# A change to a kernel

A Trainium2 kernel in Tile. Each change is traced through the code before it is run; then its result is given, and at the end why.

## The inputs

From the reference program:

~~~python
kernel_name = 'mk_flamingo_gated_d2_seqx_r4_c6ae40'
~~~

The reference program's inputs, by name, type and shape:

~~~text
x: float32 [16, 128, 512]
ctx_512: float32 [16, 128, 128]
g_xattn: float32 [2]
g_ffn: float32 [2]
L0_xattn_Wq: float32 [2048, 512]
L0_xattn_w_kc_q: float32 [16, 128, 384]
L0_xattn_w_kc_kv: float32 [16, 128, 128]
L0_xattn_W_qr: float32 [16, 384, 64]
L0_xattn_W_kr: float32 [16, 128, 64]
L0_xattn_Wo: float32 [512, 2048]
L0_ffn_Wr: float32 [512, 8]
L0_ffn_br: float32 [8]
L0_ffn_W1: float32 [512, 2048]
L0_ffn_b1: float32 [2048]
L0_ffn_W2: float32 [2048, 512]
L0_ffn_b2: float32 [512]
L0_ffn_A1: float32 [8, 16, 512]
L0_ffn_B1: float32 [8, 2048, 16]
L0_ffn_A2: float32 [8, 16, 2048]
L0_ffn_B2: float32 [8, 512, 16]
L1_xattn_Wq: float32 [512, 512]
L1_xattn_Wkv_expand: float32 [1024, 128]
L1_xattn_Wout: float32 [512, 512]
L1_ffn_U: float32 [8, 512, 64]
L1_ffn_V: float32 [8, 64, 512]
L1_ffn_W1: float32 [512, 512]
L1_ffn_b1: float32 [512]
L1_ffn_W2: float32 [512, 8]
L1_ffn_b2: float32 [8]
~~~

## The kernel

This version passes the check below. Parts that the changes do not touch are left out, as marked.

~~~python
from contextlib import ExitStack
import concourse.bass as bass
import concourse.tile as tile
from concourse import mybir
from concourse.bass import ts
from concourse.masks import make_causal_mask, make_identity
from concourse._compat import with_exitstack
F32 = mybir.dt.float32
AF = mybir.ActivationFunctionType
ALU = mybir.AluOpType
AX = mybir.AxisListType
PSUM = bass.MemoryType.PSUM
P = 128
NB = 16
D = 512
ND = D // P
GB = 4
NG = NB // GB
GT = GB * P
H = 16
NPAIR = H // 2
R = 64
QC = 3
FF = 2048
NF = FF // P
E = 8
ER = 16
# ... lines 28 to 33 stand in the diff
@with_exitstack
# ... lines 35 to 41 stand in the diff
    m_vT, m_uT, m_w1, m_b1, m_w2, m_b2,
    out,
):
    nc = tc.nc
    const = ctx.enter_context(tc.tile_pool(name="const", bufs=1))
    xp = ctx.enter_context(tc.tile_pool(name="xp", bufs=1))
    wp = ctx.enter_context(tc.tile_pool(name="wp", bufs=1))
    lnp = ctx.enter_context(tc.tile_pool(name="lnp", bufs=2))
    ps_mm = ctx.enter_context(tc.tile_pool(name="ps_mm", bufs=4, space=PSUM))
    ps_tr = ctx.enter_context(tc.tile_pool(name="ps_tr", bufs=2, space=PSUM))
    ps_acc = ctx.enter_context(tc.tile_pool(name="ps_acc", bufs=2, space=PSUM))
    def mm_tile(name):
        return ps_mm.tile([P, 512], F32, tag="mm", name=name)
    def tr_tile(name):
        return ps_tr.tile([P, 512], F32, tag="tr", name=name)
    def acc_tile(name):
        return ps_acc.tile([P, 512], F32, tag="acc", name=name)
    flip = [0]
    def evacuate(dst, src):
        flip[0] ^= 1
        if flip[0]:
            nc.vector.tensor_copy(dst, src)
        else:
            nc.scalar.copy(dst, src)
    ident = const.tile([P, P], F32, name="ident")
    make_identity(nc, ident)
    causal = const.tile([P, P], F32, name="causal")
    make_causal_mask(nc, causal, mask_val=MASKED)
    eps_t = const.tile([P, 1], F32, name="eps_t")
    nc.gpsimd.memset(eps_t, EPS)
    order = const.tile([P, E], F32, name="order")
    for e in range(E):
        nc.gpsimd.memset(order[:, e : e + 1], float(E - e))
    xt = []
    for b in range(NB):
        t = xp.tile([P, D], F32, tag=f"x{b}", name=f"x{b}")
        xt.append(t)
# ... lines 79 to 94 stand in the diff
        n = f"{layer}_{g}"
        xnT = lnp.tile([P, ND, GT], F32, tag="xnT", name=f"xnT_{n}", bufs=1)
        mv = lnp.tile([P, GB, 2], F32, tag="mv", name=f"mv_{n}")
        for i in range(GB):
            st = lnp.tile([P, 6], F32, tag="st", name=f"st_{n}_{i}")
            nc.vector.bn_stats(st, xt[g * GB + i])
            nc.vector.bn_aggr(mv[:, i, :], st)
        rstd = lnp.tile([P, GB], F32, tag="rstd", name=f"rstd_{n}")
        nc.scalar.activation(rstd, mv[:, :, 1], AF.Sqrt, bias=eps_t)
        nc.vector.reciprocal(rstd, rstd)
        for i in range(GB):
            xn = lnp.tile([P, D], F32, tag="xn", name=f"xn_{n}_{i}")
            nc.vector.tensor_scalar(
                xn, xt[g * GB + i], mv[:, i, 0:1], rstd[:, i : i + 1],
                ALU.subtract, ALU.mult,
            )
            tr = tr_tile(f"xtr_{n}_{i}")
            for c in range(ND):
# ... lines 113 to 118 stand in the diff
        nmx = small.tile([P, 4], F32, tag="nmx", name=f"nmx_{n}")
        nc.vector.tensor_reduce(
            nmx, src.rearrange("p (i l) -> p i l", l=P), AX.X, ALU.max, negate=True
        )
        den = small.tile([P, 4], F32, tag="den", name=f"den_{n}")
        for i in range(4):
            nc.scalar.activation(
                dst[:, ts(i, P)], src[:, ts(i, P)], AF.Exp,
                bias=nmx[:, i : i + 1], accum_out=den[:, i : i + 1],
            )
        rden = small.tile([P, 4], F32, tag="rden", name=f"rden_{n}")
        nc.vector.reciprocal(rden, den)
        d3 = dst.rearrange("p (i l) -> p i l", l=P)
        nc.gpsimd.tensor_tensor(
# ... lines 133 to 138 stand in the diff
                out=kv, in_=kvc[g * GB : (g + 1) * GB].rearrange("b l d -> l b d")
            )
            return kv
        def rope(g, kv):
            kvr = ap.tile([P, GB, P], F32, tag="kvr", name=f"kvr_{g}", bufs=1)
            rot = ap.tile([P, GB, P], F32, tag="e", name=f"rot_{g}", bufs=3)
            half = P // 2
            cos_b = cos_sb.unsqueeze(1).to_broadcast([P, GB, P])
            nc.gpsimd.tensor_tensor(kvr, kv, cos_b, ALU.mult)
            for lo, hi in ((0, half), (half, 0)):
                nc.gpsimd.tensor_tensor(
                    rot[:, :, lo : lo + half], kv[:, :, hi : hi + half],
                    sin_sb[:, lo : lo + half].unsqueeze(1).to_broadcast([P, GB, half]),
                    ALU.mult,
                )
            nc.gpsimd.tensor_tensor(
                kvr[:, :, :half], kvr[:, :, :half], rot[:, :, :half], ALU.subtract
            )
            nc.gpsimd.tensor_tensor(
                kvr[:, :, half:], kvr[:, :, half:], rot[:, :, half:], ALU.add
            )
            tr = tr_tile(f"kvtr_{g}")
            for i in range(GB):
                nc.tensor.transpose(tr[:, ts(i, P)], kvr[:, i, :], ident)
            kvT = ap.tile([P, GT], F32, tag="kv", name=f"kvT_{g}", bufs=1)
            evacuate(kvT, tr)
            return kvr, kvT
        def key(g, p, kvT):
            k_ps = mm_tile(f"k_ps{g}_{p}")
            nc.tensor.matmul(k_ps, wkr_sb[:, ts(p, P)], kvT, start=True, stop=True)
            k_p = ap.tile([P, GT], F32, tag=f"k{p}", name=f"k_{g}_{p}", bufs=1)
            evacuate(k_p, k_ps)
            return k_p
        def query(g, p, xnT):
            q_ps = mm_tile(f"q_ps{g}_{p}")
            for c in range(ND):
                nc.tensor.matmul(
                    q_ps, fq[:, c, ts(p, P)], xnT[:, c, :],
                    start=(c == 0), stop=(c == ND - 1),
                )
            q_p = ap.tile([P, GT], F32, tag=f"q{p}", name=f"q_{g}_{p}", bufs=1)
            evacuate(q_p, q_ps)
# ... lines 181 to 183 left out
        with tc.tile_pool(name="fold", bufs=3, side="right") as fp:
            kv_0 = load_kv(0)
            for b in range(GB):
                nc.scalar.dma_start(out=xt[b], in_=x[b])
            loaded = []
            def load_pair(p):
                wq_p = fp.tile([P, 2, D], F32, tag="wq", name=f"wq_{p}")
                wcq_p = fp.tile([P, 2, QC, P], F32, tag="wcq", name=f"wcq_{p}")
                wqr_p = fp.tile([P, 2, QC, R], F32, tag="wqr", name=f"wqr_{p}")
                hs = slice(2 * p, 2 * p + 2)
                nc.sync.dma_start(
                    out=wcq_p, in_=wcqT[hs].rearrange("h (p c) k -> p h c k", c=QC)
                )
                nc.sync.dma_start(
                    out=wqr_p, in_=wqr[hs].rearrange("h (p c) r -> p h c r", c=QC)
# ... lines 199 to 203 left out
                loaded.append((wq_p, wcq_p, wqr_p))
            load_pair(0)
            nc.scalar.dma_start(out=cos_sb, in_=cos_t)
            nc.scalar.dma_start(out=sin_sb, in_=sin_t)
            nc.scalar.dma_start(out=wkr_sb, in_=wkr)
            nc.scalar.dma_start(out=gates[:, 0:2], in_=g_x.partition_broadcast(P))
            nc.scalar.dma_start(out=gates[:, 2:4], in_=g_f.partition_broadcast(P))
            nc.scalar.activation(gates, gates, AF.Tanh)
            def fold_first(p):
                _, wcq_p, wqr_p = loaded[p]
                m_sb = fp.tile([P, 2, R], F32, tag="m", name=f"m_{p}")
                for j in range(2):
                    m_ps = mm_tile(f"m_ps{p}_{j}")
# ... lines 217 to 221 left out
                    nc.vector.tensor_copy(m_sb[:, j, :], m_ps[:, ts(j, R)])
                return m_sb
            def fold_second(p, m_sb):
                wq_p = loaded[p][0]
                for j in range(2):
                    f_ps = mm_tile(f"f_ps{p}_{j}")
                    for c in range(ND):
                        nc.tensor.matmul(
                            f_ps[:, ts(c, P)], wq_p[:, j, ts(c, P)], m_sb,
                            start=True, stop=True,
                        )
                    nc.scalar.copy(
                        fq[:, :, ts(2 * p + j, R)],
                        f_ps.rearrange("p (c r) -> p c r", r=P)[:, :, ts(j, R)],
# ... lines 236 to 238 left out
            m_next = fold_first(0)
            kvr_0, kvT_0 = rope(0, kv_0)
            for p in range(NPAIR):
                m_now = m_next
                if p + 3 < NPAIR:
                    load_pair(p + 3)
                if p + 1 < NPAIR:
                    m_next = fold_first(p + 1)
                fold_second(p, m_now)
                k_0.append(key(0, p, kvT_0))
                if p == 0:
                    xnT_0 = layernorm_T("a0", 0)
                q_0.append(query(0, p, xnT_0))
            for p in range(NPAIR):
                wckv_p = fp.tile([P, 2, P], F32, tag="wckv", name=f"wckv_{p}", bufs=4)
                nc.sync.dma_start(
                    out=wckv_p, in_=wckv[2 * p : 2 * p + 2].rearrange("h k d -> k h d")
                )
                wo_p = fp.tile([P, 2, D], F32, tag="wo", name=f"wo_{p}", bufs=4)
                nc.sync.dma_start(
                    out=wo_p,
                    in_=woT[2 * p * P : (2 * p + 2) * P, :].rearrange("(h p) d -> p h d", p=P),
                )
                for j in range(2):
                    o_ps = mm_tile(f"o_ps{p}_{j}")
                    nc.tensor.matmul(
                        o_ps, wckv_p[:, j, :], wo_p[:, j, :], start=True, stop=True
                    )
# ... lines 267 to 273 stand in the diff
        nc.sync.dma_start(out=a1_sb, in_=f_a1T.rearrange("(c p) r -> p c r", p=P))
        b1_sb = wf.tile([P, FF], F32, name="b1_sb")
        nc.sync.dma_start(out=b1_sb, in_=f_b1T)
        a2_sb = wf.tile([P, NF, E * ER], F32, name="a2_sb")
        nc.sync.dma_start(out=a2_sb, in_=f_a2T.rearrange("(c p) r -> p c r", p=P))
        b2_sb = wf.tile([P, D], F32, name="b2_sb")
        nc.sync.dma_start(out=b2_sb, in_=f_b2T)
# ... lines 281 to 288 stand in the diff
            if g == 0:
                kvr, k_r, q_r = kvr_0, k_0, q_0
            else:
                kvr, kvT = rope(g, load_kv(g))
                xnT = layernorm_T("a0", g)
                k_r, q_r = [], []
                for p in range(NPAIR):
                    k_r.append(key(g, p, kvT))
                    q_r.append(query(g, p, xnT))
            def attend(i, hf):
                scores = [mm_tile(f"s_ps{g}_{i}_{hf}_{j}") for j in range(2)]
                for n in range(4):
                    p = 4 * hf + n
                    for j in range(2):
                        rows = slice(j * R, (j + 1) * R)
                        nc.tensor.matmul(
                            scores[j][:, ts(n, P)],
                            q_r[p][rows, ts(i, P)], k_r[p][rows, ts(i, P)],
                            start=True, stop=True,
                        )
                es = []
                for j in range(2):
                    n = f"{g}_{i}_{hf}_{j}"
                    e = ap.tile([P, 4 * P], F32, tag="e", name=f"e_{n}", bufs=3)
                    exp_normalised(sp, scores[j], e, f"a0_{n}")
                    es.append(e)
                return es
            def gather(i, hf, es):
                cx = []
                for j in range(2):
                    n = f"{g}_{i}_{hf}_{j}"
                    tr = tr_tile(f"etr_{n}")
                    for m in range(4):
                        nc.tensor.transpose(tr[:, ts(m, P)], es[j][:, ts(m, P)], ident)
                    eT = ap.tile([P, 4 * P], F32, tag="eT", name=f"eT_{n}")
                    evacuate(eT, tr)
                    c_ps = acc_tile(f"c_ps{n}")
                    nc.tensor.matmul(c_ps, kvr[:, i, :], eT, start=True, stop=True)
                    c_sb = ap.tile(
                        [P, 4 * P], F32, tag=f"c{hf}{j}", name=f"c_{n}", bufs=1
                    )
                    evacuate(c_sb, c_ps)
                    cx.append(c_sb)
                return cx
            steps = [(i, hf) for i in range(GB) for hf in range(2)]
            ahead, cx = attend(*steps[0]), {}
            for s, (i, hf) in enumerate(steps):
                now = ahead
                if s + 1 < len(steps):
                    ahead = attend(*steps[s + 1])
                cx[hf] = gather(i, hf, now)
                if hf == 0:
                    continue
                o_ps = mm_tile(f"y_ps{g}_{i}")
                for h in range(H):
                    nc.tensor.matmul(
                        o_ps, cx[h // 8][h % 2][:, ts(h % 8 // 2, P)], fo[:, h, :],
                        start=(h == 0), stop=(h == H - 1),
                    )
                residual(g * GB + i, o_ps, gate_x[0])
    w2_sb = wp.tile([P, NF, D], F32, tag="w32a", name="w2_sb")
    for s in range(2):
        rows = slice(s * FF // 2, (s + 1) * FF // 2)
        nc.sync.dma_start(
            out=w2_sb[:, s * NF // 2 : (s + 1) * NF // 2, :],
            in_=f_w2[rows].rearrange("(c p) d -> p c d", p=P),
        )
    aqo_sb = wp.tile([P, 2 * ND, D], F32, tag="w16", name="aqo_sb")
    nc.sync.dma_start(out=aqo_sb[:, :ND, :], in_=a_wqT.rearrange("(c p) d -> p c d", p=P))
    nc.sync.dma_start(out=aqo_sb[:, ND:, :], in_=a_woT.rearrange("(c p) d -> p c d", p=P))
    akv_sb = wp.tile([P, 2 * D], F32, tag="w4", name="akv_sb")
    nc.sync.dma_start(out=akv_sb, in_=a_wkvT)
    with tc.tile_pool(name="f0", bufs=1) as fp, tc.tile_pool(name="f0t", bufs=4) as tp, \
            tc.tile_pool(name="f0s", bufs=1) as sp:
        for g in range(NG):
            xnT = layernorm_T("f0", g)
            r_ps = mm_tile(f"r_ps{g}")
            for i in range(GB):
                for c in range(ND):
                    nc.tensor.matmul(
                        r_ps[:, ts(i, E)], xnT[:, c, ts(i, P)], wr_sb[:, c, :],
                        start=(c == 0), stop=(c == ND - 1),
                    )
            def small(name, w=E):
                shape = [P, GB, w] if w > 1 else [P, GB]
                return sp.tile(shape, F32, tag=name, name=f"{name}_{g}")
            def per_token(v):
                return v.unsqueeze(2).to_broadcast([P, GB, E])
            pr = small("pr")
            nc.vector.tensor_tensor(
                pr, r_ps[:, : GB * E].rearrange("p (i e) -> p i e", e=E),
                br_sb.unsqueeze(1).to_broadcast([P, GB, E]), ALU.add,
# ... lines 381 to 383 left out
            nc.vector.tensor_tensor(pr, pr, per_token(top), ALU.subtract)
            nc.scalar.activation(pr, pr, AF.Exp)
            tot = small("tot", 1)
            nc.vector.tensor_reduce(tot, pr, AX.X, ALU.add)
            nc.vector.reciprocal(tot, tot)
            nc.vector.tensor_tensor(pr, pr, per_token(tot), ALU.mult)
            w_k, sel_k = [], []
            for k in range(2):
# ... lines 392 to 395 left out
                nc.vector.tensor_tensor(
                    sel, sel, order.unsqueeze(1).to_broadcast([P, GB, E]), ALU.mult
# ... lines 398 to 401 left out
                if k == 0:
                    nc.vector.scalar_tensor_tensor(pr, sel, -4.0, pr, ALU.mult, ALU.add)
                w_k.append(w)
                sel_k.append(sel)
            wsum = small("wsum", 1)
            nc.vector.tensor_tensor(wsum, w_k[0], w_k[1], ALU.add)
            selT, wT = [], []
            for k in range(2):
                for what, dst in (("sel", selT), ("w", wT)):
                    wide = tp.tile([P, GB * E, ER], F32, tag="t", name=f"{what}x_{g}_{k}")
                    if what == "sel":
                        src = sel_k[k].rearrange("p i e -> p (i e)")
                        nc.gpsimd.tensor_copy(
                            wide, src.unsqueeze(2).to_broadcast([P, GB * E, ER])
                        )
                    else:
                        nc.gpsimd.tensor_copy(
                            wide.rearrange("p (i e) r -> p i (e r)", e=E),
                            w_k[k].unsqueeze(2).to_broadcast([P, GB, P]),
                        )
                    wide = wide.rearrange("p (i e) r -> p i (e r)", e=E)
                    tr = tr_tile(f"{what}tr_{g}_{k}")
                    for i in range(GB):
                        nc.tensor.transpose(tr[:, ts(i, P)], wide[:, i, :], ident)
                    t = fp.tile([P, GT], F32, tag=f"{what}T{k}", name=f"{what}T_{g}_{k}")
                    evacuate(t, tr)
                    dst.append(t)
            t_ps = mm_tile(f"t_ps{g}")
            for c in range(ND):
                nc.tensor.matmul(
                    t_ps, a1_sb[:, c, :], xnT[:, c, :], start=(c == 0), stop=(c == ND - 1)
                )
            t1 = []
            for k in range(2):
                t = fp.tile([P, GT], F32, tag=f"t1_{k}", name=f"t1_{g}_{k}")
                nc.vector.scalar_tensor_tensor(
                    t, t_ps, LORA_SCALE, selT[k], ALU.mult, ALU.mult
                )
                t1.append(t)
            t2_ps = [acc_tile(f"t2_ps{g}_{k}") for k in range(2)]
            mix = []
            def up(f):
                h_ps = mm_tile(f"h_ps{g}_{f}")
                for c in range(ND):
                    nc.tensor.matmul(
                        h_ps, w1_sb[:, c, ts(f, P)], xnT[:, c, :],
                        start=(c == 0), stop=(c == ND - 1),
                    )
                base = tp.tile([P, GT], F32, tag="t", name=f"base_{g}_{f}")
                nc.scalar.activation(
                    base, h_ps, AF.Identity, bias=bias1_sb[:, f : f + 1]
                )
                act = []
                for k in range(2):
                    l_ps = mm_tile(f"l_ps{g}_{f}_{k}")
                    nc.tensor.matmul(
                        l_ps, b1_sb[:, ts(f, P)], t1[k], start=True, stop=True
                    )
                    a = tp.tile([P, GT], F32, tag="t", name=f"a_{g}_{f}_{k}")
                    nc.vector.tensor_tensor(a, l_ps, base, ALU.add)
                    nc.scalar.activation(a, a, AF.Gelu_apprx_tanh)
                    nc.vector.tensor_tensor(a, a, wT[k], ALU.mult)
                    act.append(a)
                m = fp.tile([P, GT], F32, tag=f"mix{f}", name=f"mix_{g}_{f}")
                nc.gpsimd.tensor_tensor(m, act[0], act[1], ALU.add)
                mix.append(m)
                return act
            def adapt(f, act):
                for k in range(2):
                    nc.tensor.matmul(
                        t2_ps[k], a2_sb[:, f, :], act[k],
                        start=(f == 0), stop=(f == NF - 1),
                    )
            for f in range(NF):
                adapt(f, up(f))
            t2 = []
            for k in range(2):
                t = tp.tile([P, GT], F32, tag="t", name=f"t2_{g}_{k}")
                nc.vector.scalar_tensor_tensor(
                    t, t2_ps[k], LORA_SCALE, selT[k], ALU.mult, ALU.mult
                )
                t2.append(t)
            nc.gpsimd.tensor_tensor(t2[0], t2[0], t2[1], ALU.add)
            for i in range(GB):
                y_ps = mm_tile(f"fy_ps{g}_{i}")
                for f in range(NF):
                    nc.tensor.matmul(
                        y_ps, mix[f][:, ts(i, P)], w2_sb[:, f, :],
                        start=(f == 0), stop=False,
                    )
                nc.tensor.matmul(
                    y_ps, t2[0][:, ts(i, P)], b2_sb, start=False, stop=True
                )
                y = tp.tile([P, D], F32, tag="t", name=f"fy_{g}_{i}")
                nc.vector.scalar_tensor_tensor(
# ... lines 497 to 659 stand in the diff
        np.float32(10000.0), np.arange(0, P, 2, dtype=np.float32) / np.float32(P)
    )
    freqs = np.arange(P, dtype=np.float32)[:, None] * inv.astype(np.float32)[None, :]
    sin = np.repeat(np.sin(freqs), 2, axis=-1).astype(np.float32)
    cos = np.repeat(np.cos(freqs), 2, axis=-1).astype(np.float32)
    return sin, cos
def kernel(**inputs):
    import numpy as np
    import concourse.bacc as bacc
    from concourse.bass_utils import run_bass_kernel_spmd as run
    a = {k: np.asarray(v) for k, v in inputs.items()}
    sin, cos = _rope_tables()
# ... lines 672 to 677 stand in the diff
        "wcqT": a["L0_xattn_w_kc_q"].transpose(0, 2, 1),
        "wqr": a["L0_xattn_W_qr"],
        "wckv": a["L0_xattn_w_kc_kv"],
        "woT": a["L0_xattn_Wo"].T,
        "wkr": a["L0_xattn_W_kr"].transpose(1, 0, 2).reshape(P, H * R),
        "sin_t": sin,
        "cos_t": cos,
        "f_wr": a["L0_ffn_Wr"],
        "f_br": a["L0_ffn_br"],
        "f_w1": a["L0_ffn_W1"],
        "f_b1": a["L0_ffn_b1"],
        "f_w2": a["L0_ffn_W2"],
        "f_b2": a["L0_ffn_b2"],
        "f_a1T": a["L0_ffn_A1"].reshape(E * ER, D).T,
        "f_b1T": a["L0_ffn_B1"].transpose(0, 2, 1).reshape(E * ER, FF),
        "f_a2T": a["L0_ffn_A2"].reshape(E * ER, FF).T,
        "f_b2T": a["L0_ffn_B2"].transpose(0, 2, 1).reshape(E * ER, D),
        "a_wqT": a["L1_xattn_Wq"].T,
        "a_wkvT": a["L1_xattn_Wkv_expand"].T,
        "a_woT": a["L1_xattn_Wout"].T,
        "m_vT": a["L1_ffn_V"].reshape(K2 * R2, D).T,
        "m_uT": a["L1_ffn_U"].transpose(0, 2, 1).reshape(K2 * R2, D),
        "m_w1": a["L1_ffn_W1"],
        "m_b1": a["L1_ffn_b1"],
        "m_w2": a["L1_ffn_W2"],
        "m_b2": a["L1_ffn_b2"],
    }
    nc = bacc.Bacc("TRN2", target_bir_lowering=False, num_devices=1)
    sent, aps = {}, []
    for name, v in arrays.items():
        v = np.ascontiguousarray(v)
        sent[f"in_{name}"] = v
        aps.append(
            nc.dram_tensor(
# ... lines 712 to 714 left out
    aps.append(nc.dram_tensor("out_0", (NB, P, D), F32, kind="ExternalOutput").ap())
# ... lines 716 to 719 left out
~~~

## The check

Each version is built for the chip and then run in the instruction-level simulator with its race detector on. The run must end, and the outputs must be finite and agree with the reference within bounds. A version can fail by a data race, a semaphore race, a deadlock, NaN or inf, wrong values, a read of memory that it has not written, or a refusal by the build. The simulator fills memory that was never written with NaN and refuses most reads of bytes that still belong to an earlier tile. Tile gives a tile its slot at its first write; tiles of one tag take their slots in the order in which the code first writes them, while other ready work may be reordered; a deadlock over slots is found when the kernel is built. The race detector takes semaphore waits and drains, with what follows from them, as order. Queue order serves between TensorE's matmuls and transposes, except in the row-tile case below; on another engine it does not order a compute instruction's write after an earlier compute instruction's read, whatever the distance. It also counts as data races, when nothing orders them, two engines on one PSUM bank and 32-partition quadrant, reads included; two matmuls from different row tiles of one tiling mode into one bank and quadrant; and two Pool instructions in which different Q7 cores both read or both write the same 16 partitions, the cores being counted from each operand's start partition. A wait on an engine's compute instruction covers its earlier compute instructions. Most reads of SBUF or PSUM bytes last written under another tensor's name are refused, padding included.

## Change 1, to the kernel above

~~~diff
--- before.py
+++ after.py
@@ -28,6 +28,9 @@
 LORA_SCALE = 2.0
 HD = 32
 K2 = 8
+BK = 32
+NK = P // BK
+AHEAD = 2
 R2 = 64
 EPS = 1e-5
 MASKED = -3.4028234663852886e38
@@ -35,7 +38,7 @@
 def kernel_body(
     ctx: ExitStack,
     tc: tile.TileContext,
-    x, kvc, g_x, g_f,
+    x, kvc, kvcT, g_x, g_f,
     wq, wcqT, wqr, wckv, woT, wkr, sin_t, cos_t,
     f_wr, f_br, f_w1, f_b1, f_w2, f_b2, f_a1T, f_b1T, f_a2T, f_b2T,
     a_wqT, a_wkvT, a_woT,
@@ -79,16 +82,14 @@
     gates = const.tile([P, 4], F32, name="gates")
     gate_x = [gates[:, i : i + 1] for i in range(2)]
     gate_f = [gates[:, 2 + i : 3 + i] for i in range(2)]
-    cos_sb = const.tile([P, P], F32, name="cos_sb")
-    sin_sb = const.tile([P, P], F32, name="sin_sb")
     wkr_sb = wp.tile([P, H * R], F32, tag="w4", name="wkr_sb")
     fq = wp.tile([P, ND, H * R], F32, tag="w16", name="fq")
     fo = wp.tile([P, H, D], F32, tag="w32a", name="fo")
     wr_sb = const.tile([P, ND, E], F32, name="wr_sb")
     br_sb = const.tile([P, E], F32, name="br_sb")
     bias1_sb = const.tile([P, NF], F32, name="bias1_sb")
-    bias2_sb = const.tile([P, D], F32, name="bias2_sb")
-    mw2_sb = const.tile([P, ND, K2], F32, name="mw2_sb")
+    mw2_sb = const.tile([P, ND, BK], F32, name="mw2_sb")
+    nc.gpsimd.memset(mw2_sb, 0.0)
     mb1_sb = const.tile([P, ND], F32, name="mb1_sb")
     mb2_sb = const.tile([P, K2], F32, name="mb2_sb")
     def layernorm_T(layer, g):
@@ -113,6 +114,10 @@
                 nc.tensor.transpose(tr[:, ts(c, P)], xn[:, ts(c, P)], ident)
             evacuate(xnT[:, :, ts(i, P)], tr.rearrange("p (c t) -> p c t", t=P))
         return xnT
+    def matmul(*args, **kw):
+        tc.keep_in_program_order(nc.tensor.matmul(*args, **kw))
+    def transpose(*args):
+        tc.keep_in_program_order(nc.tensor.transpose(*args))
     def residual(b, ps, gate):
         nc.vector.scalar_tensor_tensor(xt[b], ps, gate, xt[b], ALU.mult, ALU.add)
     def exp_normalised(small, src, dst, n):
@@ -133,6 +138,8 @@
             d3, d3, rden.unsqueeze(2).to_broadcast([P, 4, P]), ALU.mult
         )
     with tc.tile_pool(name="a0", bufs=2) as ap, tc.tile_pool(name="a0s", bufs=3) as sp:
+        cos_sb = ap.tile([P, P], F32, name="cos_sb", bufs=1)
+        sin_sb = ap.tile([P, P], F32, name="sin_sb", bufs=1)
         def load_kv(g):
             kv = ap.tile([P, GB, P], F32, tag="kv", name=f"kv_{g}", bufs=1)
             nc.sync.dma_start(
@@ -267,7 +274,8 @@
                     evacuate(fo[:, 2 * p + j, :], o_ps)
         for b in range(GB, NB):
             nc.scalar.dma_start(out=xt[b], in_=x[b])
-        wf = ctx.enter_context(tc.tile_pool(name="wf", bufs=1, side="right"))
+        wf_pool = tc.tile_pool(name="wf", bufs=1, side="right")
+        wf = wf_pool.__enter__()
         w1_sb = wf.tile([P, ND, FF], F32, tag="w1_sb", name="w1_sb")
         nc.sync.dma_start(out=w1_sb, in_=f_w1.rearrange("(c p) f -> p c f", p=P))
         a1_sb = wf.tile([P, ND, E * ER], F32, name="a1_sb")
@@ -281,8 +289,9 @@
         nc.sync.dma_start(out=wr_sb, in_=f_wr.rearrange("(c p) e -> p c e", p=P))
         nc.sync.dma_start(out=br_sb, in_=f_br.partition_broadcast(P))
         nc.sync.dma_start(out=bias1_sb, in_=f_b1.rearrange("(c p) -> p c", p=P))
+        bias2_sb = wf.tile([P, D], F32, name="bias2_sb")
         nc.sync.dma_start(out=bias2_sb, in_=f_b2.partition_broadcast(P))
-        nc.sync.dma_start(out=mw2_sb, in_=m_w2.rearrange("(c p) e -> p c e", p=P))
+        nc.sync.dma_start(out=mw2_sb[:, :, :K2], in_=m_w2.rearrange("(c p) e -> p c e", p=P))
         nc.sync.dma_start(out=mb1_sb, in_=m_b1.rearrange("(c p) -> p c", p=P))
         nc.sync.dma_start(out=mb2_sb, in_=m_b2.partition_broadcast(P))
         for g in range(NG):
@@ -497,163 +506,282 @@
                     y, bias2_sb, wsum[:, i : i + 1], y_ps, ALU.mult, ALU.add
                 )
                 residual(g * GB + i, y, gate_f[0])
-    mw_sb = wf.tile([P, 3 * ND, D], F32, tag="w1_sb", name="mw_sb")
+    wf_pool.__exit__(None, None, None)
+    wm = ctx.enter_context(tc.tile_pool(name="wm", bufs=1, side="right"))
+    mw_sb = wm.tile([P, 3 * ND, D], F32, name="mw_sb")
     for i, w in enumerate((m_w1, m_vT, m_uT)):
         nc.sync.dma_start(
             out=mw_sb[:, i * ND : (i + 1) * ND, :], in_=w.rearrange("(c p) d -> p c d", p=P)
         )
-    with tc.tile_pool(name="a1", bufs=2) as ap, tc.tile_pool(name="a1s", bufs=3) as sp:
+    scratch = wp.tile([P, 4, H, P], F32, tag="w32a", name="scratch")
+    nc.gpsimd.memset(scratch[:, : AHEAD + 1], 0.0)
+    with tc.tile_pool(name="l1", bufs=2) as ap, tc.tile_pool(name="l1s", bufs=3) as sp, \
+            tc.tile_pool(name="l1d", bufs=2, space=bass.MemoryType.DRAM) as dp:
         scale = 1.0 / float(HD) ** 0.5
         causal_b = causal.unsqueeze(1).to_broadcast([P, 4, P])
-        for g in range(NG):
-            kv = ap.tile([P, GB, P], F32, tag="kv", name=f"kv1_{g}", bufs=1)
+        other = ap.tile([P, H, P], F32, tag="eb", name="other_blocks", bufs=1)
+        tokens = {}
+        def moments(layer, g):
+            mv = tokens.get((layer, g))
+            if mv is None:
+                mv = sp.tile([P, GB, 2], F32, tag=f"mv_{layer}", name=f"mv_{layer}_{g}")
+                tokens[layer, g] = mv
+                if layer == "a1":
+                    for i in range(GB):
+                        moment(layer, g, i)
+            return mv
+        def moment(layer, g, i):
+            st = lnp.tile([P, 6], F32, tag="st", name=f"st_{layer}_{g}_{i}")
+            nc.vector.bn_stats(st, xt[g * GB + i])
+            nc.vector.bn_aggr(moments(layer, g)[:, i, :], st)
+        def deviations(layer, g, mv):
+            rstd = sp.tile([P, GB], F32, tag=f"rstd_{layer}", name=f"rstd_{layer}_{g}")
+            nc.scalar.activation(rstd, mv[:, :, 1], AF.Sqrt, bias=eps_t)
+            nc.vector.reciprocal(rstd, rstd)
+            return rstd
+        def normal(layer, g, i, mv, rstd):
+            xn = lnp.tile([P, D], F32, tag="xn", name=f"xn_{layer}_{g}_{i}")
+            nc.vector.tensor_scalar(
+                xn, xt[g * GB + i], mv[:, i, 0:1], rstd[:, i : i + 1],
+                ALU.subtract, ALU.mult,
+            )
+            return xn
+        def layernorm_T_by_blocks(layer, g):
+            n = f"{layer}_{g}"
+            xb = ap.tile([P, ND, GB, P], F32, tag="xb", name=f"xb_{n}", bufs=1)
+            pool = ap if layer == "a1" else lnp
+            xnT = pool.tile([P, ND, GT], F32, tag="xnT", name=f"xnT_{n}", bufs=1)
+            mv = moments(layer, g)
+            rstd = deviations(layer, g, mv)
+            for i in range(GB):
+                xn = normal(layer, g, i, mv, rstd)
+                nc.vector.transpose(xb[:, :, i, :], xn.rearrange("p (c w) -> p c w", c=ND))
+            src = xb.rearrange("p c b (j t) -> p (c b) j t", t=BK)
+            dst = xnT.rearrange("p c (b t) -> p (c b) t", t=P)
+            for i in range(NK):
+                for j in range(NK):
+                    nc.sync.dma_start(
+                        out=dst[ts(j, BK), :, ts(i, BK)], in_=src[ts(i, BK), :, j, :]
+                    )
+            return xnT
+        kvT, xa, ks, qs = {}, {}, {}, {}
+        def prepare(g):
+            kvT[g] = ap.tile([P, GT], F32, tag="kvT", name=f"kv1T_{g}")
             nc.sync.dma_start(
-                out=kv, in_=kvc[g * GB : (g + 1) * GB].rearrange("b l d -> l b d")
-            )
-            tr = tr_tile(f"kv1tr_{g}")
-            for i in range(GB):
-                nc.tensor.transpose(tr[:, ts(i, P)], kv[:, i, :], ident)
-            kvT = ap.tile([P, GT], F32, tag="kvT", name=f"kv1T_{g}", bufs=1)
-            evacuate(kvT, tr)
-            ks = []
-            for c in range(ND):
-                k_ps = mm_tile(f"k1_ps{g}_{c}")
-                nc.tensor.matmul(k_ps, akv_sb[:, ts(c, P)], kvT, start=True, stop=True)
-                k_c = ap.tile([P, GT], F32, tag=f"k{c}", name=f"k1_{g}_{c}", bufs=1)
-                evacuate(k_c, k_ps)
-                ks.append(k_c)
-            xnT = layernorm_T("a1", g)
-            qs = []
-            for c in range(ND):
-                q_ps = mm_tile(f"q1_ps{g}_{c}")
-                for d in range(ND):
-                    nc.tensor.matmul(
-                        q_ps, aqo_sb[:, d, ts(c, P)], xnT[:, d, :],
-                        start=(d == 0), stop=(d == ND - 1),
-                    )
-                q_c = ap.tile([P, GT], F32, tag=f"q{c}", name=f"q1_{g}_{c}", bufs=1)
-                evacuate(q_c, q_ps)
-                qs.append(q_c)
-            def attend(i):
-                v_ps = acc_tile(f"v1_ps{g}_{i}")
-                nc.tensor.matmul(v_ps, kvT[:, ts(i, P)], akv_sb[:, D:], start=True, stop=True)
-                v = ap.tile([P, D], F32, tag="v", name=f"v1_{g}_{i}")
-                evacuate(v, v_ps)
-                scores = [mm_tile(f"s1_ps{g}_{i}_{j}") for j in range(4)]
-                for jp in range(2):
-                    for c in range(ND):
-                        for j in (2 * jp, 2 * jp + 1):
-                            rows = slice(j * HD, (j + 1) * HD)
-                            nc.tensor.matmul(
-                                scores[j][:, ts(c, P)],
-                                qs[c][rows, ts(i, P)], ks[c][rows, ts(i, P)],
-                                start=True, stop=True,
-                            )
-                es = []
-                for j in range(4):
-                    n = f"{g}_{i}_{j}"
-                    e = ap.tile([P, 4 * P], F32, tag="e", name=f"e1_{n}", bufs=8)
-                    nc.vector.scalar_tensor_tensor(
-                        e.rearrange("p (c l) -> p c l", l=P),
-                        scores[j].rearrange("p (c l) -> p c l", l=P),
-                        scale, causal_b, ALU.mult, ALU.add,
-                    )
-                    exp_normalised(sp, e, e, f"a1_{n}")
-                    es.append(e)
-                return v, es
-            def project(i, v, es):
-                eTs = []
-                for j in range(4):
-                    n = f"{g}_{i}_{j}"
-                    tr = tr_tile(f"e1tr_{n}")
-                    for c in range(ND):
-                        nc.tensor.transpose(tr[:, ts(c, P)], es[j][:, ts(c, P)], ident)
-                    eT = ap.tile([P, 4 * P], F32, tag=f"eT{j}", name=f"e1T_{n}", bufs=1)
-                    evacuate(eT, tr)
-                    eTs.append(eT)
-                o_ps = acc_tile(f"o1_ps{g}_{i}")
+                out=kvT[g].rearrange("d (b l) -> d b l", l=P),
+                in_=kvcT[:, g * GB : (g + 1) * GB, :],
+            )
+            xa[g] = layernorm_T_by_blocks("a1", g)
+            ks[g], qs[g] = [], []
+        def keys(g, c):
+            k_ps = tr_tile(f"k1_ps{g}_{c}")
+            matmul(k_ps, akv_sb[:, ts(c, P)], kvT[g], start=True, stop=True)
+            k_c = ap.tile([P, GT], F32, tag=f"k{c}", name=f"k1_{g}_{c}", bufs=1)
+            evacuate(k_c, k_ps)
+            ks[g].append(k_c)
+        def queries(g, c):
+            q_ps = tr_tile(f"q1_ps{g}_{c}")
+            for d in range(ND):
+                matmul(
+                    q_ps, aqo_sb[:, d, ts(c, P)], xa[g][:, d, :],
+                    start=(d == 0), stop=(d == ND - 1),
+                )
+            q_c = ap.tile([P, GT], F32, tag=f"q{c}", name=f"q1_{g}_{c}")
+            evacuate(q_c, q_ps)
+            qs[g].append(q_c)
+        vs, eTs, oTs = {}, {}, {}
+        def score(b):
+            g, i = divmod(b, GB)
+            v_ps = tr_tile(f"v1_ps{b}")
+            matmul(
+                v_ps, kvT[g][:, ts(i, P)], akv_sb[:, D:], start=True, stop=True
+            )
+            vs[b] = ap.tile([P, D], F32, tag="v", name=f"v1_{b}", bufs=AHEAD + 1)
+            nc.scalar.copy(vs[b], v_ps)
+            scores = [mm_tile(f"s1_ps{b}_{j}") for j in range(4)]
+            for jp in range(2):
                 for c in range(ND):
-                    for j in range(4):
-                        h = 4 * c + j
-                        nc.tensor.matmul(
-                            o_ps[j * HD : (j + 1) * HD, ts(c, P)],
-                            v[:, ts(h, HD)], eTs[j][:, ts(c, P)],
+                    for j in (2 * jp, 2 * jp + 1):
+                        rows = slice(j * HD, (j + 1) * HD)
+                        matmul(
+                            scores[j][:, ts(c, P)],
+                            qs[g][c][rows, ts(i, P)], ks[g][c][rows, ts(i, P)],
                             start=True, stop=True,
                         )
-                oT = ap.tile([P, 4 * P], F32, tag="oT", name=f"o1T_{g}_{i}", bufs=1)
-                evacuate(oT, o_ps)
-                y_ps = acc_tile(f"y1_ps{g}_{i}")
-                for c in range(ND):
-                    nc.tensor.matmul(
-                        y_ps, oT[:, ts(c, P)], aqo_sb[:, ND + c, :],
-                        start=(c == 0), stop=(c == ND - 1),
-                    )
-                residual(g * GB + i, y_ps, gate_x[1])
-            ahead = attend(0)
-            for i in range(GB):
-                now, ahead = ahead, attend(i + 1) if i + 1 < GB else None
-                project(i, *now)
-    with tc.tile_pool(name="f1", bufs=2) as fp, tc.tile_pool(name="f1s", bufs=2) as sp:
-        for g in range(NG):
-            xnT = layernorm_T("f1", g)
-            hs = []
-            for c in range(ND):
-                h_ps = mm_tile(f"h1_ps{g}_{c}")
-                for d in range(ND):
-                    nc.tensor.matmul(
-                        h_ps, mw_sb[:, d, ts(c, P)], xnT[:, d, :],
-                        start=(d == 0), stop=(d == ND - 1),
-                    )
-                h_c = fp.tile([P, GT], F32, tag=f"h{c}", name=f"h1_{g}_{c}", bufs=1)
-                nc.scalar.activation(h_c, h_ps, AF.Relu, bias=mb1_sb[:, c : c + 1])
-                hs.append(h_c)
-            l_ps = acc_tile(f"l1_ps{g}")
+            eb = scratch[:, AHEAD + 1] if b % 2 else other
+            eT = eTs[b] = scratch[:, b % (AHEAD + 1)]
+            for j in range(4):
+                e = ap.tile([P, 4 * P], F32, tag="e", name=f"e1_{b}_{j}", bufs=4)
+                nc.vector.scalar_tensor_tensor(
+                    e.rearrange("p (c l) -> p c l", l=P),
+                    scores[j].rearrange("p (c l) -> p c l", l=P),
+                    scale, causal_b, ALU.mult, ALU.add,
+                )
+                exp_normalised(sp, e, e, f"a1_{b}_{j}")
+                nc.vector.transpose(
+                    eb[:, 4 * j : 4 * j + 4, :], e.rearrange("p (c l) -> p c l", l=P)
+                )
+            for q in range(NK):
+                for k in range(q + 1):
+                    nc.sync.dma_start(
+                        out=eT[ts(k, BK), :, ts(q, BK)], in_=eb[ts(q, BK), :, ts(k, BK)]
+                    )
+        def values(b):
+            o_ps = acc_tile(f"o1_ps{b}")
+            for c in range(ND):
+                for j in range(4):
+                    h = 4 * c + j
+                    matmul(
+                        o_ps[j * HD : (j + 1) * HD, ts(c, P)],
+                        vs[b][:, ts(h, HD)], eTs[b][:, 4 * j + c, :],
+                        start=True, stop=True,
+                    )
+            oTs[b] = ap.tile([P, 4 * P], F32, tag="oT", name=f"o1T_{b}", bufs=1)
+            nc.scalar.copy(oTs[b], o_ps)
+        def project(b):
+            y_ps = acc_tile(f"y1_ps{b}")
+            for c in range(ND):
+                matmul(
+                    y_ps, oTs[b][:, ts(c, P)], aqo_sb[:, ND + c, :],
+                    start=(c == 0), stop=(c == ND - 1),
+                )
+            residual(b, y_ps, gate_x[1])
+            moment("f1", b // GB, b % GB)
+        xf, hs, share, avT = {}, {}, {}, {}
+        ready = {"projected": 0, "ranked": GB}
+        def advance(what, n):
+            ready[what] += n
+            g = len(xf)
+            if g < NG and ready["projected"] >= GB * (g + 1) and ready["ranked"] >= GB * (g + 1):
+                hs[g], avT[g] = [], []
+                if g < NG - 1:
+                    xf[g] = layernorm_T_by_blocks("f1", g)
+                else:
+                    mv = moments("f1", g)
+                    last.extend((mv, deviations("f1", g, mv)))
+                    xf[g] = lnp.tile([P, ND, GT], F32, tag="xnT", name=f"xnT_f1_{g}", bufs=1)
+        last = []
+        def normalise_last(i):
+            g = NG - 1
+            xn = normal("f1", g, i, *last)
+            tr = tr_tile(f"xtr_f1_{g}_{i}")
+            for c in range(ND):
+                transpose(tr[:, ts(c, P)], xn[:, ts(c, P)], ident)
+            evacuate(xf[g][:, :, ts(i, P)], tr.rearrange("p (c t) -> p c t", t=P))
+        def hidden(g, c):
+            h_ps = tr_tile(f"h1_ps{g}_{c}")
+            for d in range(ND):
+                matmul(
+                    h_ps, mw_sb[:, d, ts(c, P)], xf[g][:, d, :],
+                    start=(d == 0), stop=(d == ND - 1),
+                )
+            h_c = ap.tile([P, GT], F32, tag=f"h{c}", name=f"h1_{g}_{c}", bufs=1)
+            nc.scalar.activation(h_c, h_ps, AF.Relu, bias=mb1_sb[:, c : c + 1])
+            hs[g].append(h_c)
+        def shares(g):
+            l_ps = tr_tile(f"l1_ps{g}")
             for i in range(GB):
                 for c in range(ND):
-                    nc.tensor.matmul(
-                        l_ps[:, ts(i, K2)], hs[c][:, ts(i, P)], mw2_sb[:, c, :],
+                    matmul(
+                        l_ps[ts(i, BK), :P], mw2_sb[:, c, :], hs[g][c][:, ts(i, P)],
                         start=(c == 0), stop=(c == ND - 1),
                     )
-            al = sp.tile([P, GB, K2], F32, tag="al", name=f"al_{g}")
+            lt = sp.tile([P, NK, BK], F32, tag="lt", name=f"lt_{g}", bufs=1)
+            nc.vector.transpose(lt.rearrange("p n k -> p (n k)"), l_ps[:, :P])
+            al = lt[:, :, :K2]
             nc.vector.tensor_tensor(
-                al, l_ps[:, : GB * K2].rearrange("p (i k) -> p i k", k=K2),
-                mb2_sb.unsqueeze(1).to_broadcast([P, GB, K2]), ALU.add,
-            )
-            red = sp.tile([P, GB], F32, tag="red", name=f"red_{g}")
-            red_b = red.unsqueeze(2).to_broadcast([P, GB, K2])
+                al, al, mb2_sb.unsqueeze(1).to_broadcast([P, NK, K2]), ALU.add
+            )
+            red = sp.tile([P, NK], F32, tag="red", name=f"red_{g}")
+            red_b = red.unsqueeze(2).to_broadcast([P, NK, K2])
             nc.vector.tensor_reduce(red, al, AX.X, ALU.max)
             nc.vector.tensor_tensor(al, al, red_b, ALU.subtract)
             nc.scalar.activation(al, al, AF.Exp)
             nc.vector.tensor_reduce(red, al, AX.X, ALU.add)
             nc.vector.reciprocal(red, red)
             nc.vector.tensor_tensor(al, al, red_b, ALU.mult)
+            ls = sp.tile([P, P], F32, tag="ls", name=f"ls_{g}", bufs=1)
+            nc.vector.transpose(ls, lt.rearrange("p n k -> p (n k)"))
+            held = dp.tile([K2, GT], F32, tag="held", name=f"held_{g}")
             for i in range(GB):
-                b = g * GB + i
-                v_ps = mm_tile(f"vx_ps{b}")
-                for d in range(ND):
-                    nc.tensor.matmul(
-                        v_ps, xnT[:, d, ts(i, P)], mw_sb[:, ND + d, :],
-                        start=(d == 0), stop=(d == ND - 1),
-                    )
-                av = fp.tile([P, D], F32, tag="av", name=f"av_{b}")
-                nc.vector.tensor_tensor(
-                    av.rearrange("p (k r) -> p k r", r=R2),
-                    v_ps.rearrange("p (k r) -> p k r", r=R2),
-                    al[:, i, :].unsqueeze(2).to_broadcast([P, K2, R2]), ALU.mult,
-                )
-                tr = tr_tile(f"avtr_{b}")
+                nc.sync.dma_start(out=held[:, ts(i, P)], in_=ls[i * BK : i * BK + K2, :])
+            share[g] = ap.tile([P, ND, GT], F32, tag="share", name=f"share_{g}", bufs=1)
+            pairs = held.rearrange("(c j) t -> j c t", j=2)
+            for j in range(2):
+                nc.sync.dma_start(
+                    out=share[g][ts(j, R2)], in_=pairs[j].partition_broadcast(R2)
+                )
+        def ranks(g, c):
+            v_ps = tr_tile(f"vx_ps{g}_{c}")
+            for d in range(ND):
+                matmul(
+                    v_ps, mw_sb[:, ND + d, ts(c, P)], xf[g][:, d, :],
+                    start=(d == 0), stop=(d == ND - 1),
+                )
+            a = share[g][:, c, :]
+            nc.vector.tensor_tensor(a, v_ps, a, ALU.mult)
+            avT[g].append(a)
+            advance("ranked", 1)
+        def mixture(g, i):
+            y_ps = acc_tile(f"my_ps{g}_{i}")
+            for c in range(ND):
+                matmul(
+                    y_ps, avT[g][c][:, ts(i, P)], mw_sb[:, 2 * ND + c, :],
+                    start=(c == 0), stop=(c == ND - 1),
+                )
+            b = g * GB + i
+            residual(b, y_ps, gate_f[1])
+            nc.sync.dma_start(out=out[b], in_=xt[b])
+            if g == NG - 2:
+                normalise_last(i)
+        def prepare_units(g):
+            yield 0, lambda: prepare(g)
+            for c in range(ND):
+                yield 4, lambda c=c: queries(g, c)
+        def ffn_units(g):
+            for c in range(ND):
+                yield 4, lambda c=c: hidden(g, c)
+            yield 1, lambda: shares(g)
+            for c in range(ND):
+                yield 4, lambda c=c: ranks(g, c)
+            for i in range(GB):
+                yield 4, lambda i=i: mixture(g, i)
+        fill = []
+        for g in range(1, NG):
+            fill += [(-1, n, u) for n, u in prepare_units(g)]
+            if g >= 2:
+                f = g - 2
+                fill += [(GB * f + GB + AHEAD, n, u) for n, u in ffn_units(f)]
+        units = list(ffn_units(NG - 2))
+        fill += [(NB + AHEAD - 4, n, u) for n, u in units[:-GB]]
+        fill += [(NB + AHEAD, n, u) for n, u in units[-GB:]]
+        def take(step, matmuls):
+            while fill and matmuls > 0 and fill[0][0] <= step:
+                _, n, unit = fill.pop(0)
+                unit()
+                matmuls -= n
+        for _, unit in prepare_units(0):
+            unit()
+        for c in range(ND):
+            keys(0, c)
+        for s in range(NB + AHEAD):
+            b = s - AHEAD
+            if s < NB:
+                score(s)
+            if s < NB - 1 and s % GB == GB - 1:
                 for c in range(ND):
-                    nc.tensor.transpose(tr[:, ts(c, P)], av[:, ts(c, P)], ident)
-                avT = fp.tile([P, D], F32, tag="avT", name=f"avT_{b}")
-                evacuate(avT, tr)
-                y_ps = acc_tile(f"my_ps{b}")
-                for c in range(ND):
-                    nc.tensor.matmul(
-                        y_ps, avT[:, ts(c, P)], mw_sb[:, 2 * ND + c, :],
-                        start=(c == 0), stop=(c == ND - 1),
-                    )
-                residual(b, y_ps, gate_f[1])
-                nc.sync.dma_start(out=out[b], in_=xt[b])
+                    keys(s // GB + 1, c)
+            take(s, 4)
+            if b >= 0:
+                values(b)
+            take(s, 4)
+            if b >= 0:
+                project(b)
+                advance("projected", 1)
+            take(s, 5)
+        take(NB + AHEAD, 1000)
+        for _, unit in ffn_units(NG - 1):
+            unit()
 def _rope_tables():
     import numpy as np
     inv = np.float32(1.0) / np.power(
@@ -672,6 +800,7 @@
     arrays = {
         "x": a["x"],
         "kvc": a["ctx_512"],
+        "kvcT": a["ctx_512"].transpose(2, 0, 1),
         "g_x": a["g_xattn"],
         "g_f": a["g_ffn"],
         "wq": a["L0_xattn_Wq"],
~~~

### Trace

1. The diff, hunk by hunk.
 - Constants BK=32, NK=4, AHEAD=2; new input `kvcT`.
 - `cos_sb`/`sin_sb` move to pool a0, `bias2_sb` to wf; `mw2_sb` widens to [P,4,32] and is zeroed by Pool; its DMA fills `[:, :, :K2]`.
 - Helpers `matmul`/`transpose` wrap TensorE calls in `tc.keep_in_program_order`.
 - wf is entered and exited by hand; pool wm takes the right side.
 - Layer 1 is rewritten: `scratch` (tag w32a), pool l1 (`ap`, bufs=2), l1s (`sp`, bufs=3), DRAM pool l1d. DVE block transposes plus DMAs replace PE transposes. PSUM tags: mm (4) for scores, tr (2) for v, keys, queries, hidden, shares, ranks and the transposes of `normalise_last`, acc (2) for values and outputs. A `fill` list interleaves units.
 - The host array `kvcT` is added.

2. Are the causal blocks of `eT` all written? `nc.gpsimd.memset(scratch[:, : AHEAD + 1], 0.0)` zeroes slots 0..2. The DMAs write block (k,q) for k = 0..q: 10 of 16 blocks. Blocks with k > q keep zero, which is right, because causal weights vanish there. DVE transposes each 32x32 block in place, so `eb[ts(q), :, ts(k)]` holds the transposed (q,k) block and lands at partitions k, columns q. Slot 3 (`scratch[:, 3]`) serves as `eb` for odd b and is fully written by four transposes (j = 0..3 covering 16 rows) before its DMAs. The other `eb` is written likewise. Every byte read has a writer.

3. Is `mw2_sb` defined in columns 8..31? The memset covers all 32 and the DMA overwrites the first 8, so the M=32 matmul in `shares` writes 32 partitions per i at starts 0, 32, 64, 96: all 128. The DVE transpose of `l_ps[:, :P]` then reads only written bytes. `ls` rows `i*32 .. i*32+8` are the shares. One accumulation group at a time is open per quadrant. No fault.

4. SBUF space in layer 1, bytes per partition. const 3*512+324 = 1860; xp 32768; wp 4096+16384+32768 = 53248; lnp 8192+4096+144 = 12432; wm 12*512*4 = 24576. In `ap`: eb, xb, xnT 24576; kvT 4096; k 8192; q 16384; v 6144; e 8192; oT 2048; h 8192; share 8192: 86016. sp: 1504. Sum 212404; rounding small tiles up to 32 bytes adds 396, giving 212800. The Trainium skill puts usable SBUF at about 208 KiB = 212992. It fits narrowly; the exact reserve is approximate, so a refusal is only a small possibility.

5. The fill order. `fill += [(-1, n, u) for n, u in prepare_units(g)]` gives every prepare unit threshold -1. The list begins: prepare(1), queries(1,0..3), prepare(2), queries(2,0..3), then ffn units of group 0 at threshold 6. `prepare_units` weights are 0 and then 4 each.

6. First trips of `take`. Step 0, after score(0): `take(s, 4)` runs prepare(1) and queries(1,0). The second `take(s, 4)` runs queries(1,1). `take(s, 5)` runs queries(1,2), leaving 1, then queries(1,3), leaving -3. Step 1, after score(1): the head is prepare(2) with -1 <= 1, so prepare(2) and queries(2,0) run; next queries(2,1); then queries(2,2) and queries(2,3). Thus all four query units of group 2 are traced before score(2).

7. Does `q` have a slot for group 2 then? `q_c = ap.tile([P, GT], F32, tag=f"q{c}", name=f"q1_{g}_{c}")` takes the pool default, 2. Tag q0 receives q1_0_0, q1_1_0, q1_2_0. The third needs the slot of the first. That tile is read by `qs[g][c][rows, ts(i, P)]` in score(b) with g = b//4 = 0, so by score(0) to score(3). A release depends on all accessors; score(2) and score(3) come later in the code. `evacuate(q_c, q_ps)` for group 2 therefore waits for score(3)'s matmuls.

8. Can score(2) and score(3) go ahead meanwhile? `q_ps = tr_tile(...)` uses tag tr with two banks. queries(2,0) and queries(2,1) fill both banks, and neither is evacuated, by step 7. queries(2,2)'s first matmul has no bank. score(2)'s opening matmul writes `v_ps = tr_tile(f"v1_ps{b}")`, which also comes behind queries(2,2) and (2,3) in tag order. Its score matmuls write mm tiles, so they need no tr bank. Might they be lifted ahead of the stuck query? They are issued by the wrapper `tc.keep_in_program_order(nc.tensor.matmul(*args, **kw))`, as are the queries; on its plain meaning that holds them behind queries(2,2). The cycle closes: queries(2,2) waits for a tr bank, the bank for the evacuation into q1_2_0, that for score(3)'s reads of q1_0_0, and those for queries(2,2).

9. Is there a way out through other tags? Tag k has one slot, but keys(1) comes at step 3, after score(3), and is not involved. `kvT[2]` also reuses `kvT[0]`'s slot (bufs=2), which score(2) and score(3) read, yet queries(2) does not read kvT, so that DMA alone would merely wait. `xa[2]` needs the xnT slot of xa[1], last read by queries(1,3), which can finish: q1_1_* takes the second free slot. So step 8's query matmuls have their operands, and only the banks are lacking. Nothing frees a bank.

10. Remaining places, briefly. AHEAD+1 = 3 `v` tiles and 3 `eT` slots match values(b) at step b+2, with score(b+3) later. `oT` with one slot is read by project(b) before the next values. In `values`, the four j matmuls use all K=128 rows with column tiles 0, 32, 64, 96, so no row tiles mix. In `score`, row tiles j write separate `scores[j]` banks. `held` is written by four DMAs before the broadcast reads, through a pool tile whose dependencies Tile tracks.

11. Forecast. The slot cycle of steps 6 to 8 does not depend on timing once program order is kept, and shows when the kernel is built. The tight space of step 4 is only a possible refusal. The expected result is a deadlock over the `q` and `tr` slots, found at the build. The remaining doubt is how strictly `keep_in_program_order` binds, since its body is not printed.

Verdict before the run: it deadlocks (chance of passing: 9 in 100).

### Result

The version deadlocked.

~~~text
DeadlockException: Deadlock detected!
Tile kv1T_2_5896 (needed by I-5897, InstDMACopy from kernel.py::570) is waiting for a slot of tag 'kvT' of pool 'l1' (bufs=2); all of that tag's slots are held by kv1T_0_5556, kv1T_1_5734.
Tile q1_2_0_5949 (needed by I-5950, InstTensorCopy from kernel.py::66) is waiting for a slot of tag 'q0' of pool 'l1' (bufs=2); all of that tag's slots are held by q1_0_0_5609, q1_1_0_5787.
Tile q1_ps2_2_5958 (needed by I-5959, InstMatmult from kernel.py::118) is waiting for a slot of tag 'tr' of pool 'ps_tr' (bufs=2); all of that tag's slots are held by q1_ps2_0_5944, q1_ps2_1_5951.
Tile q1_2_1_5956 (needed by I-5957, InstTensorCopy from kernel.py::68) is waiting for a slot of tag 'q1' of pool 'l1' (bufs=2); all of that tag's slots are held by q1_0_1_5616, q1_1_1_5794.
If the tiles on a line above must be live at the same time, raise bufs= for their tag or give some of them another tag.
  line 845, in kernel: with tile.TileContext(nc) as tc:
~~~

## Trying a fix

Steps 5 to 8 found it: the -1 threshold traces `queries(2, c)` before `score(2)`. The message's q0 and q1 slots held by groups 0 and 1, and its two full `tr` banks blocking `q1_ps2_2`, are that cycle; the `kvT` line comes from the same early `prepare(2)`.

~~~diff
--- before.py
+++ after.py
@@ -749,5 +749,5 @@
         fill = []
         for g in range(1, NG):
-            fill += [(-1, n, u) for n, u in prepare_units(g)]
+            fill += [(GB * (g - 1) - 1, n, u) for n, u in prepare_units(g)]
             if g >= 2:
                 f = g - 2
~~~

Thresholds become -1, 3 and 7. Group 2 is prepared in step 3, after `score(3)`, the last reader of group 0's `q` and `kvT`; group 3 follows `ffn_units(0)` in step 9, still before `keys(3, c)` in step 11. Every slot of layer 1 then waits only for accesses traced earlier. No bytes are added, so the narrow margin of step 4 stays; the risk is a fault in the new layer that the deadlock hid. Chance of passing: 79 in 100.

The patched version passed the check.

The patched version passes, so the early tracing of group 2's units, `queries(2, c)` among them, was the fault and nothing hidden behind it fails; it was not run on a chip. The patch cures the fault and gives up only the tracing of group 2's preparation in step 1, now in step 3. Group 3's threshold of 7 does not bind, since FIFO order reaches its units in step 9.

## Why change 1 failed

The deciding rule comes from the code and the message: a third tile of a two-slot tag may not come, in kept program order, before readers of both tiles that hold the slots, where the copies that wait for a slot hold the banks that a matmul ahead of those readers needs. Before the change, each group made its queries in its own trip of the loop, after the previous group's scores, so no reader was left behind.

On a chip. The build stops while the instructions are being ordered, so no program exists and nothing reaches a chip.

The trace in hindsight. The forecast was right. Step 8 decided it, on the count in steps 6 and 7, which recounts correctly. Step 8 rested on the plain meaning of `keep_in_program_order`, whose body is not printed; the deadlock agrees with that reading but does not name it. Step 9 rightly kept the `kvT` wait apart as not the closing link, though the message also lists it. The possible refusal for space in step 4 is settled: the patched version has the same pools and tiles and built. The smaller points closed in steps 2, 3 and 10 stand unchanged in that version, which passed.

To carry over. When units of a later group are interleaved ahead of time under kept program order, run the fill loop by hand. Where the copy that waits for a reused slot holds a bank, check that every reader of the slot's earlier tile comes before the first matmul that needs that bank. A slot wait that holds nothing the readers need, such as that of `kvT`, merely waits.
